# A change to a kernel

A Trainium2 kernel in Tile for eight cores. Each change is traced through the code before it is run; then its result is given, and at the end why.

## The inputs

From the reference program:

~~~python
kernel_name = 'mk_conv_preact_d1_conv_nchw128_fff1d3'
_drawn_inputs = setup_float32
def setup_float32(seed: int = 0):
    np.random.seed(seed)
    _w = jnp.asarray
    def _rec_inputs():
        import jax
        import jax.numpy as jnp
        _gk = jax.random.key(0)
        x = -0.0003972 + 0.9999 * jax.random.normal(jax.random.fold_in(_gk, 1), (64, 128, 64, 25), jnp.float32)
        return x
    x = _rec_inputs()
    def _L0_conv_setup():
        import jax, jax.numpy as jnp
        import numpy as np
        N_HEAD = 8
        key = jax.random.key(0)
        ks = jax.random.split(key, 5)
        N, C, T, V = (64, 128, 64, 25)
        x = jax.random.normal(ks[0], (N, C, T, V), dtype=jnp.float32)
        Wa = jax.random.normal(ks[1], (C, C), dtype=jnp.float32) * (1.0 / np.sqrt(C))
        ba = jax.random.normal(ks[2], (C,), dtype=jnp.float32) * 0.01
        Wp = jax.random.normal(ks[3], (C, C), dtype=jnp.float32) * (1.0 / np.sqrt(C))
        bp = jax.random.normal(ks[4], (C,), dtype=jnp.float32) * 0.01
        temp = jnp.ones((N_HEAD, 1), dtype=jnp.float32)
        denom_bias = jnp.zeros((N_HEAD, 1, 1), dtype=jnp.float32)
        return {'x': x, 'Wa': Wa, 'ba': ba, 'Wp': Wp, 'bp': bp, 'temp': temp, 'denom_bias': denom_bias}
    _L0_conv_all = _L0_conv_setup()
    _L0_conv_in = {k: v for k, v in _L0_conv_all.items() if k in ('Wa', 'ba', 'Wp', 'bp', 'temp', 'denom_bias', )}
    del _L0_conv_all
    return {
        "x": x,
        "L0_conv_Wa": _L0_conv_in["Wa"],
        "L0_conv_ba": _L0_conv_in["ba"],
        "L0_conv_Wp": _L0_conv_in["Wp"],
        "L0_conv_bp": _L0_conv_in["bp"],
        "L0_conv_temp": _L0_conv_in["temp"],
        "L0_conv_denom_bias": _L0_conv_in["denom_bias"],
    }
def setup_float32(seed=0):
    import zlib
    import numpy as np
    out = dict(_drawn_inputs(seed))
    spreads = {'L0_conv_temp': (1.0, 0.6), 'L0_conv_denom_bias': (0.0, 2.0)}
    factors = {'L0_conv_Wa': 25.622, 'L0_conv_ba': 200.0, 'L0_conv_Wp': 25.876, 'L0_conv_bp': 8.0}
    for name, (base, spread) in spreads.items():
        noise = np.random.default_rng([zlib.crc32(name.encode()), seed]).standard_normal(out[name].shape)
        drawn = base * np.exp(spread * noise) if base else spread * noise
        out[name] = jnp.asarray(drawn.astype(out[name].dtype))
    for name, factor in factors.items():
        out[name] = (out[name] * factor).astype(out[name].dtype)
    return out
def setup_inputs():
    return {k: jnp.asarray(v).astype(jnp.bfloat16) for k, v in setup_float32(0).items()}
~~~

## The kernel

This version passes the check below. Parts that the changes do not touch are left out, as marked.

~~~python
import numpy as np
import ml_dtypes
from concourse import mybir, bass
from concourse.libnrt import PhysicalAddress, get_dma_mask_from_physical, logical_to_physical_core_id
BF = mybir.dt.bfloat16
F32 = mybir.dt.float32
F16 = mybir.dt.float16
A = mybir.AluOpType
AF = mybir.ActivationFunctionType
AX = mybir.AxisListType.X
EPS_DEN = 1e-8
NB = 13
T = 1600
HALF = [(0, 6), (6, 13)]
LO = [0, 768]
LEN = [768, 832]
RING = 3
PERIOD = 232.9
CHOICE = dict(
    xn='20111000', sqA='22012110', evA='11010010', sqB='00221101', evB='11001000', cr='01000001', sq1='11010101',
    q='10010011', prA='11011000', prB='00000000', pr0='10101111', qT='00010000', cr2='11101110', yA='00001000',
    fA='01001000', gA='00000000', yB='01010000', fB='11110000', gB='00100100')
FIRST = dict(
    bn0=621.5, bn1=930.9, bn2=-96.4, bn3=337.2, f0=-10.9, f1=686.7, f2=-103.4, f3=550.2, f4=-628.1, xn=-22.6,
    WA=-548.5, wA=-244.0, sqA=73.4, TA=454.9, evA=-419.5, WB=-431.9, wB=-28.4, sqB=62.9, TB=84.0, evB=-41.4,
    triA=-249.9, sumA=-130.7, sumB=-177.5, split=-132.4, turn=220.9, cr=-145.3, carA=-21.5, triB=-196.9,
    carB=168.3, lnA=102.2, invA=327.9, mulA=657.0, lnB=5.4, invB=-563.0, mulB=215.3, lgA=393.8, lgB=-131.8,
    sq1=361.5, max0=-347.6, max1=180.6, max2=399.6, max3=22.3, e=-434.6, q=74.7, C=-55.7, d=173.9, lnd=8.1,
    prA=246.9, prB=102.1, pr0=442.3, q2=890.9, qt=400.3, qT=-182.2, triA2=-107.1, sumA2=88.0, sumB2=313.1,
    split2=-255.0, turn2=-147.0, cr2=-24.8, carA2=-263.4, triB2=-60.5, carB2=125.2, ldA=20.7, selA=334.9,
    rA=-461.2, yA=5.1, oA=-308.7, fA=-676.5, gA=-20.0, ldB=-189.3, selB=459.8, rB=-637.2, yB=192.3, oB=84.5,
    fB=396.3, gB=848.5, X=42.3, wait=344.4, N=-286.4, XA=247.3, XB=115.0)
LAG = 0.2
class Plan:
    def __init__(self, pools):
        self.jobs, self.names, self.pools = [], {}, dict(pools)
    def add(self, name, engine, time, after, run, take=None, give=None, at=0.0, rank=0.0):
        kind, s = name.rsplit(".", 1)
        options = engine if isinstance(engine, dict) else {engine: time}
        engine = list(options)[int(CHOICE.get(kind, "0" * 8)[int(s)])]
        job = dict(name=name, kind=kind, engine=engine, time=options[engine], run=run, take=take, options=options,
                   give=give, at=at, rank=rank, after=[self.names[a] for a in after if a in self.names], users=[])
        for a in job["after"]:
            a["users"].append(job)
        self.jobs.append(job)
        self.names[name] = job
    def order(self):
        tail = {}
        for job in reversed(self.jobs):
            tail[job["name"]] = job["time"] + max([tail[u["name"]] + LAG for u in job["users"]], default=0.0)
        key = lambda job: job["rank"] + FIRST.get(job["kind"], -tail[job["name"]])
        free = dict(self.pools)
        engine_free = {}
        left = list(self.jobs)
        done, now, placed, gives = {}, 0.0, [], []
        while left:
            for t, kind in [g for g in gives if g[0] <= now]:
                free[kind] += 1
            gives = [g for g in gives if g[0] > now]
            moved, next_time = False, float("inf")
            for job in sorted(left, key=key):
                if any(a["name"] not in done for a in job["after"]):
                    continue
                engine = job["engine"]
                ready = max([job["at"], engine_free.get(engine, 0.0)] + [
                    done[a["name"]][0] + (LAG if done[a["name"]][1] != engine else 0.06) for a in job["after"]])
                if ready > now + 1e-9:
                    next_time = min(next_time, ready)
                    continue
                if job["take"] and not free[job["take"]]:
                    continue
                if job["take"]:
                    free[job["take"]] -= 1
                end = now + job["time"]
                engine_free[engine] = end
                done[job["name"]] = (end, engine)
                if job["give"]:
                    gives.append((end + LAG, job["give"]))
                placed.append((now, job, engine))
                left.remove(job)
                moved = True
                break
            if not moved:
                next_time = min([next_time] + [g[0] for g in gives])
                assert next_time < float("inf"), [job["name"] for job in left[:9]]
                now = next_time
        return placed
def input_shard_spec():
    return {"x": (("core_a", "core_b", "hbm"), None, None, None)}
def blk_tokens(b):
    return (1472, 1600) if b == 12 else (128 * b, 128 * b + 128)
def const_bf16():
    i = np.arange(128)
    eye = np.eye(128)
    tri = (i[:, None] <= i[None, :]).astype(np.float32)
    late = (i[:, None] >= 64).astype(np.float32)
    head = (i[:, None] // 16 == np.arange(8)[None, :]).astype(np.float32)
    cols = [eye, tri, tri * late, np.ones((128, 128)), np.ones((128, 128)) * late, head]
    return np.concatenate(cols, axis=1).astype(ml_dtypes.bfloat16)
def const_carry():
    cm = np.zeros((128, T), np.float32)
    t = np.arange(T)
    for k in range(12):
        cm[k] = cm[32 + k] = t >= 128 * (k + 1)
    return cm.astype(ml_dtypes.bfloat16)
def const_select():
    m = np.zeros((NB + 1, 8, NB, 8, 16), np.float32)
    for b in range(NB):
        for h in range(8):
            m[b, h, b, h] = -1.0
            m[NB, h, b, h] = 1.0
    return m.reshape(112, NB * 128).astype(np.float16)
def const_f32():
    i = np.arange(128)
    eye = np.eye(128)
    avg = (i[:, None] // 4 == i[None, :] // 4) * 0.25
    return np.concatenate([eye, avg, np.ones((128, 128))], axis=1).astype(np.float32)
def kernel(tc, ins, outs):
    nc = tc.nc
    ctx = nc.allow_low_precision(reason="bf16 operands of fp32 accumulations")
    with ctx:
        _kernel(tc, nc, ins, outs)
def _kernel(tc, nc, ins, outs):
    V, S, G, PE = nc.vector, nc.scalar, nc.gpsimd, nc.tensor
# ... lines 125 to 130 left out
    with tc.sbuf_pool(name="const", bufs=1) as cp, \
# ... lines 132 to 136 left out
        xs = [cp.tile([128, T], BF, name=f"x{s}") for s in range(8)]
        land = [lp.tile([128, 7, T], BF, name=f"land{k}") for k in range(RING)]
        cb = cp.tile([128, 5 * 128 + 8], BF, name="cb")
        cf = cp.tile([128, 384], F32, name="cf")
        cm = cp.tile([128, T], BF, name="cm")
        sel = cp.tile([112, NB, 128], F16, name="sel")
        wa_n = cp.tile([128, 128], BF, name="wa_n")
        wp_n = cp.tile([128, 128], BF, name="wp_n")
        vec = cp.tile([128, 2], BF, name="vec")
        tmpb = cp.tile([128, 8], BF, name="tmpb")
# ... lines 147 to 159 left out
        eye, tri, tri12, ones, ones64 = (cb[:, 128 * k:128 * k + 128] for k in range(5))
        eyef, avgf, onesf = (cf[:, 128 * k:128 * k + 128] for k in range(3))
        waT = cp.tile([128, 128], BF, name="waT")
        wpT = cp.tile([128, 128], BF, name="wpT")
        tb = cp.tile([128, 8], BF, name="tb")
        bias = cp.tile([128, 2], F32, name="bias")
        t0 = smp.tile([128, 1024], BF, name="T", tag="s")
        PE.transpose(t0[:, 0:128], wa_n[:], eye)
        PE.transpose(t0[:, 128:256], wp_n[:], eye)
        V.tensor_copy(out=waT[:], in_=t0[:, 0:128])
        V.tensor_scalar(out=wpT[:], in0=t0[:, 128:256], scalar1=-1.0, scalar2=None, op0=A.mult)
        V.tensor_tensor(out=tb[:], in0=tmpb[:], in1=cb[:, 640:648], op=A.mult)
        V.tensor_copy(out=bias[:, 1:2], in_=vec[:, 1:2])
        s0 = smp.tile([128, 512], F32, name="sm", tag="s")
        PE.matmul(s0[:, 0:1], lhsT=waT[:], rhs=vec[:, 1:2], start=True, stop=True)
        V.tensor_tensor(out=bias[:, 0:1], in0=vec[:, 0:1], in1=s0[:, 0:1], op=A.subtract)
        crs = [cp.tile([128, 128], BF, name=f"cr{k}") for k in range(4)]
        hls = [cp.tile([128, 44], BF, name=f"hl{k}") for k in range(4)]
        for c in crs + hls:
            V.memset(c[:], 0.0)
        eyeh = cp.tile([128, 128], F16, name="eyeh")
        V.tensor_copy(out=eyeh[:], in_=eye)
        def copy(engine, out, in_):
            if engine == "act":
                S.activation(out=out, in_=in_, func=AF.Identity)
            else:
                V.tensor_copy(out=out, in_=in_)
        epsb = cp.tile([128, 1], F32, name="epsb")
        V.memset(epsb[:], 1e-5)
        tinyb = cp.tile([128, 1], F32, name="tinyb")
        V.memset(tinyb[:], 1e-18)
        mvs = cp.tile([128, 8, 2], F32, name="mvs")
        rs = cp.tile([128, 2, 8], F32, name="rs")
        qs = [cp.tile([128, NB + 1, 8], F32, name=f"q{k}") for k in range(3)]
        for q in qs:
            V.memset(q[:, NB], 0.0)
        SL = [slice(LO[h], LO[h] + LEN[h]) for h in range(2)]
        ENG = dict(dve=V, pool=G, act=S)
        plan = Plan(dict(big=3, s=2))
        def add_stats(s):
            t = {}
            for k in range(4):
                def run(engine, k=k):
                    if k == 0:
                        t["st"] = wp.tile([128, 4, 6], F32, name="st", bufs=3)
                    V.bn_stats(out=t["st"][:, k], in_=xs[s][:, 400 * k:400 * k + 400])
                    if k == 3:
                        V.bn_aggr(out=mvs[:, s], in_=t["st"][:])
                plan.add(f"bn{k}.{s}", "dve", 0.485 + 0.1 * (k == 3), [f"bn{k - 1}.{s}"] if k else [], run,
                         at=1.4 + 0.3 * k if s == 0 else 4.0 + 1.25 * s, rank=PERIOD * s)
        def add_norm(a, z):
            n = z - a
            mean, var = mvs[:, a:z, 0], mvs[:, a:z, 1]
            t = {}
            def f0(engine):
                m2 = t["m2"] = wp.tile([128, 6], F32, name="m2")
                V.tensor_tensor(out=m2[:, 0:n], in0=mean, in1=mean, op=A.mult)
                V.tensor_tensor(out=var, in0=var, in1=m2[:, 0:n], op=A.add)
            def f1(engine):
                p = t["p"] = smp.tile([128, 512], F32, name="avg", tag="s")
                PE.matmul(p[:, 0:2 * n], lhsT=avgf, rhs=mvs[:, a:z].rearrange("p s k -> p (s k)"),
                          start=True, stop=True)
            def f2(engine):
                m2, g = t["m2"], wp.tile([128, 6, 2], F32, name="g")
                t["g"] = g
                V.tensor_copy(out=g[:, 0:n].rearrange("p s k -> p (s k)"), in_=t["p"][:, 0:2 * n])
                V.tensor_tensor(out=m2[:, 0:n], in0=g[:, 0:n, 0], in1=g[:, 0:n, 0], op=A.mult)
                V.tensor_tensor(out=m2[:, 0:n], in0=g[:, 0:n, 1], in1=m2[:, 0:n], op=A.subtract)
            def f3(engine):
                m2 = t["m2"]
                S.activation(out=m2[:, 0:n], in_=m2[:, 0:n], func=AF.Ln, bias=epsb[:])
                S.activation(out=rs[:, 0, a:z], in_=m2[:, 0:n], func=AF.Exp, scale=-0.5)
            def f4(engine):
                m2, g = t["m2"], t["g"]
                V.tensor_tensor(out=m2[:, 0:n], in0=g[:, 0:n, 0], in1=rs[:, 0, a:z], op=A.mult)
                V.tensor_scalar(out=rs[:, 1, a:z], in0=m2[:, 0:n], scalar1=-1.0, scalar2=bias[:, 1:2],
                                op0=A.mult, op1=A.add)
            last = [f"bn3.{s}" for s in range(a, z)]
            r = PERIOD * a
            plan.add(f"f0.{a}", "dve", 0.33, last, f0, rank=r)
            plan.add(f"f1.{a}", "pe", 0.1, [f"f0.{a}"], f1, take="s", rank=r)
            plan.add(f"f2.{a}", "dve", 0.46, [f"f1.{a}"], f2, give="s", rank=r)
            plan.add(f"f3.{a}", "act", 0.43, [f"f2.{a}"], f3, rank=r)
            for s in range(a, z):
                plan.add(f"f4.{s}", "dve", 0.33 if s == a else 0.001, [f"f3.{a}"], f4 if s == a else lambda engine: None,
                         rank=r)
        def add_sample(s):
            t = {}
            r = PERIOD * s
            b_of = [range(*HALF[h]) for h in range(2)]
            def add(name, engine, time, after, run, **kw):
                plan.add(f"{name}.{s}", engine, time, [a if "." in a else f"{a}.{s}" for a in after], run, rank=r, **kw)
            def before(k, *names):
                return [f"{n}.{s - k}" for n in names]
            def pad(p):
                return [p[:, c0:min(c0 + 512, 1024)] for c0 in (0, 512)]
            def xn(engine):
                t["xn"] = wp.tile([128, T], BF, name="xn", bufs=5)
# ... lines 258 to 261 left out
                    ENG[engine].tensor_scalar(out=t["xn"][:], in0=xs[s][:], scalar1=rs[:, 0, s:s + 1],
                                              scalar2=rs[:, 1, s:s + 1], op0=A.mult, op1=A.add)
            add("xn", dict(pool=1.65, dve=0.65, act=1.6), 0, ["f4"] + before(5, "oA", "oB"), xn)
            def wmat(h):
                def run(engine):
                    p = t["w", h] = bigp.tile([128, 1024], F32, name="big")
                    for c0 in range(0, LEN[h], 512):
                        n = min(512, LEN[h] - c0)
                        a = LO[h] + c0
                        PE.matmul(p[:, c0:c0 + n], lhsT=waT[:], rhs=t["xn"][:, a:a + n], start=True, stop=True)
                return run
            def wout(h):
                def run(engine):
                    if "w" not in t:
                        t["w"] = wp.tile([128, T], BF, name="w", bufs=4)
                    S.activation(out=t["w"][:, SL[h]], in_=t["w", h][:, 0:LEN[h]], func=AF.Identity, bias=bias[:, 0:1])
                return run
            def square(h):
                def run(engine):
                    if "sq" not in t:
                        t["sq"] = wp.tile([128, T], BF, name="sq", bufs=3)
                    w = t["w"][:, SL[h]]
                    if engine == "act":
                        S.activation(out=t["sq"][:, SL[h]], in_=w, func=AF.Square)
                    else:
                        ENG[engine].tensor_tensor(out=t["sq"][:, SL[h]], in0=w, in1=w, op=A.mult)
                return run
            def transposes(h):
                def run(engine):
                    tp = t["T", h] = smp.tile([128, 1024], BF, name="T", tag="s")
                    for b in b_of[h]:
                        a, z = blk_tokens(b)
                        c0 = 128 * (b - HALF[h][0])
                        PE.transpose(tp[:, c0:c0 + 128], t["sq"][:, a:z], eye)
                return run
            def evacuate(h):
                def run(engine):
                    if "sqT" not in t:
                        t["sqT"] = wp.tile([128, NB, 128], BF, name="sqT")
                    b0, b1 = HALF[h]
                    src = t["T", h][:, 0:128 * (b1 - b0)].rearrange("p (b c) -> p b c", c=128)
                    copy(engine, t["sqT"][:, b0:b1], src)
                return run
            for h, H in enumerate("AB"):
                add("W" + H, "pe", 0.42, ["xn"], wmat(h), take="big")
                add("w" + H, "act", (0.79, 0.84)[h], ["W" + H] + before(4, "yA", "yB"), wout(h), give="big")
                add("sq" + H, dict(pool=(1.6, 1.72)[h], dve=(0.47, 0.5)[h], act=(0.84, 0.9)[h]), 0, ["w" + H] + before(3, "mulA", "mulB"),
                    square(h))
                add("T" + H, "pe", 0.44, ["sq" + H], transposes(h), take="s")
                add("ev" + H, dict(dve=(0.47, 0.53)[h], act=(0.69, 0.8)[h]), 0, ["T" + H] + before(2, "triA", "sumB", "triB", "sq1"),
                    evacuate(h), give="s")
            def first_half(key):
                def run(engine):
                    p = t[key, 0] = bigp.tile([128, 1024], F32, name="big")
                    for b in b_of[0]:
                        PE.matmul(p[:, 128 * b:128 * b + 128], lhsT=t[key][:, b], rhs=tri, start=b % 4 == 0, stop=False,
                                  skip_group_check=True)
                return run
            def sums(key, h):
                def run(engine):
                    for b in range(6 * h, 6 * h + 6):
                        PE.matmul(t[key, 0][:, 1008 + b:1009 + b], lhsT=t[key][:, b], rhs=ones[:, 0:1], start=False,
                                  stop=False, skip_group_check=True)
                return run
            def split(key, hl):
                def run(engine):
                    sums = t[key, 0][:, 1008:1020]
                    V.tensor_copy(out=hl[:, 0:12], in_=sums)
                    V.tensor_tensor(out=hl[:, 32:44], in0=sums, in1=hl[:, 0:12], op=A.subtract)
                return run
            def turn_sums(key, hl):
                def run(engine):
                    PE.matmul(t[key, 0][0:44, 768:896], lhsT=hl[:], rhs=eye, start=False, stop=False,
                              skip_group_check=True)
                return run
            def copy_sums(key, cr):
                def run(engine):
                    copy(engine, cr[0:44, :], t[key, 0][0:44, 768:896])
                return run
            def second_half(key):
                def run(engine):
                    p = t[key, 1] = bigp.tile([128, 1024], F32, name="big")
                    for b in b_of[1]:
                        c0 = 128 * (b - 6)
                        w = 64 if b == 12 else 128
                        m = tri12[:, 64:128] if b == 12 else tri
                        PE.matmul(p[:, c0:c0 + w], lhsT=t[key][:, b], rhs=m, start=c0 % 512 == 0, stop=False,
                                  skip_group_check=True)
                return run
            def carry(key, cr, h):
                def run(engine):
                    for c0 in range(0, LEN[h], 512):
                        w = min(512, LEN[h] - c0)
                        PE.matmul(t[key, h][:, c0:c0 + w], lhsT=cr[:], rhs=cm[:, LO[h] + c0:LO[h] + c0 + w],
                                  start=False, stop=True, skip_group_check=True)
                return run
            def add_cumsum(key, u, k, inA, inB):
                add("triA" + u, "pe", 0.4, inA, first_half(key), take="big")
                add("sumA" + u, "pe", 0.16, ["triA" + u], sums(key, 0))
                add("sumB" + u, "pe", 0.16, ["sumA" + u] + inB, sums(key, 1))
                add("split" + u, "dve", 0.3, ["sumB" + u] + before(2, "turn" + u), split(key, hls[k]))
                add("turn" + u, "pe", 0.12, ["split" + u], turn_sums(key, hls[k]))
                add("cr" + u, dict(dve=0.2, act=0.17), 0, ["turn" + u] + before(2, "carA" + u, "carB" + u),
                    copy_sums(key, crs[k]))
                add("carA" + u, "pe", 0.4, ["cr" + u], carry(key, crs[k], 0))
                add("triB" + u, "pe", 0.45, inB, second_half(key), take="big")
                add("carB" + u, "pe", 0.43, ["cr" + u, "triB" + u], carry(key, crs[k], 1))
            add_cumsum("sqT", "", 2 * (s % 2), ["evA"], ["evB"])
            def log(h):
                def run(engine):
                    t["l", h] = wp.tile([128, 832], F32, name="l")
                    S.activation(out=t["l", h][:, 0:LEN[h]], in_=t["sqT", h][:, 0:LEN[h]], func=AF.Ln, bias=tinyb[:])
                return run
            def inverse(h):
                def run(engine):
                    if "ratio" not in t:
                        t["ratio"] = wp.tile([128, T], BF, name="ratio")
                    S.activation(out=t["ratio"][:, SL[h]], in_=t["l", h][:, 0:LEN[h]], func=AF.Exp, scale=-1.0)
                return run
            def ratio(h):
                def run(engine):
                    x = t["ratio"][:, SL[h]]
                    V.tensor_scalar(out=x, in0=x, scalar1=1e12, scalar2=None, op0=A.min)
                    V.tensor_tensor(out=x, in0=x, in1=t["sq"][:, SL[h]], op=A.mult)
                return run
            def logits(h):
                def run(engine):
                    if h == 0:
                        t["sm"] = smp.tile([128, 512], F32, name="sm", tag="s")
                    for b in b_of[h]:
                        a, z = blk_tokens(b)
                        PE.matmul(t["sm"][:, 8 * b:8 * b + 8], lhsT=t["ratio"][:, a:z], rhs=tb[:], start=b == 0,
                                  stop=False, skip_group_check=True)
                return run
            for h, H in enumerate("AB"):
                add("ln" + H, "act", 0.84, ["car" + H], log(h), give="big")
                add("inv" + H, "act", 0.79, ["ln" + H] + before(2, "lgA", "lgB"), inverse(h))
                add("mul" + H, "dve", (0.87, 0.92)[h], ["inv" + H], ratio(h))
            add("lgA", "pe", 0.15, ["mulA", "mulB"], logits(0), take="s")
            add("lgB", "pe", 0.18, ["lgA"], logits(1))
            def plus1(engine):
                t["sq1"] = wp.tile([128, NB, 128], BF, name="sq1")
                ENG[engine].tensor_scalar(out=t["sq1"][:].rearrange("p b c -> p (b c)"),
                                          in0=t["sqT"][:].rearrange("p b c -> p (b c)"),
                                          scalar1=1.0, scalar2=1.0, op0=A.mult, op1=A.add)
            add("sq1", dict(dve=0.5, pool=1.7), 0, ["evA", "evB"] + before(2, "prA", "prB"), plus1)
            def max0(engine):
                t["mx"] = wp.tile([128, 8], BF, name="mx")
                V.tensor_reduce(out=t["mx"][:], in_=t["sm"][:, 0:104].rearrange("p (b h) -> p h b", h=8), axis=AX, op=A.max)
            def max1(engine):
                PE.matmul(t["sm"][0:8, 256:384], lhsT=t["mx"][:], rhs=eye, start=False, stop=False,
                          skip_group_check=True)
            def max2(engine):
                m8 = wp.tile([8, 1], F32, name="m8")
                t["dg"] = wp.tile([8, 8], BF, name="dg")
                V.tensor_reduce(out=m8[:], in_=t["sm"][0:8, 256:384], axis=AX, op=A.max)
                V.tensor_scalar(out=t["dg"][:], in0=eye[0:8, 0:8], scalar1=m8[:], scalar2=-1.0, op0=A.mult, op1=A.mult)
            def max3(engine):
                PE.matmul(t["sm"][:, 0:104].rearrange("p (b h) -> p b h", h=8), lhsT=ones[0:8, :],
                          rhs=t["dg"][:].unsqueeze(1).to_broadcast([8, NB, 8]), start=False, stop=True,
                          skip_group_check=True)
            def expo(engine):
                t["e"] = wp.tile([128, NB, 8], BF, name="e", bufs=3)
                S.activation(out=t["e"][:].rearrange("p b h -> p (b h)"), in_=t["sm"][:, 0:104], func=AF.Exp)
            def copy_q(engine):
                copy(engine, qs[s % 3][:, 0:NB].rearrange("p b h -> p (b h)"), t["sm"][:, 0:104])
            def total_e(engine):
                p = t["C"] = smp.tile([128, 512], F32, name="C", tag="s")
# ... lines 430 to 436 left out
            def denominators(engine):
                c = t["C"][:, 0:112].rearrange("p (b h) -> p b h", h=8)
                t["ez"] = wp.tile([128, 8], F32, name="ez")
                t["d"] = wp.tile([128, 14, 8], F32, name="d")
                V.tensor_scalar(out=t["ez"][:], in0=c[:, 13], scalar1=EPS_DEN, scalar2=None, op0=A.mult)
                V.tensor_tensor(out=t["d"][:], in0=c, in1=t["ez"][:].unsqueeze(1).to_broadcast([128, 14, 8]), op=A.add)
            def log_d(engine):
                S.activation(out=t["d"][:], in_=t["d"][:], func=AF.Ln)
            add("max0", "dve", 0.18, ["lgB"], max0)
            add("max1", "pe", 0.12, ["max0"], max1)
            add("max2", "dve", 0.46, ["max1"], max2)
            add("max3", "pe", 0.06, ["max2"], max3)
            add("e", "act", 0.16, ["max3"] + before(3, "prA", "prB"), expo)
            add("q", dict(dve=0.18, act=0.2), 0, ["max3", "e"] + before(3, "qt"), copy_q, give="s")
            add("C", "pe", 0.69, ["e"], total_e, take="s")
            add("d", "dve", 0.39, ["C"], denominators, give="s")
            add("lnd", "act", 0.19, ["d"], log_d)
            def products(h):
                def run(engine):
                    if "pr" not in t:
                        t["pr"] = wp.tile([128, NB, 128], BF, name="pr")
                    b0, b1 = HALF[h]
                    n = 8 * (b1 - b0)
                    e = t["e"][:, b0:b1].rearrange("p b h -> p (b h)").unsqueeze(2).to_broadcast([128, n, 16])
                    ENG[engine].tensor_tensor(out=t["pr"][:, b0:b1].rearrange("p b (h d) -> p (b h) d", d=16),
                                              in0=t["sq1"][:, b0:b1].rearrange("p b (h d) -> p (b h) d", d=16),
                                              in1=e, op=A.mult)
                return run
            def plus_eps(engine):
                first = t["pr"][0:1, 0].rearrange("p (h d) -> p h d", d=16)
                ENG[engine].tensor_tensor(out=first, in0=first,
                                          in1=t["ez"][0:1].unsqueeze(2).to_broadcast([1, 8, 16]), op=A.add)
            add("prA", dict(pool=1.42, dve=0.87), 0, ["e", "sq1"] + before(2, "triA2", "triB2", "sumB2"), products(0))
            add("prB", dict(pool=1.64, dve=1.0), 0, ["prA"], products(1))
            add("pr0", dict(pool=0.35, dve=0.2), 0, ["prA", "d"], plus_eps)
            def exponent(engine):
                t["q2"] = wp.tile([128, NB + 1, 8], F16, name="q2")
                V.scalar_tensor_tensor(out=t["q2"][:], in0=qs[s % 3][:], scalar=-1000.0, in1=t["d"][:], op0=A.max,
                                       op1=A.add)
            def turn_q(engine):
                t["qt"] = smp.tile([128, 512], F32, name="qt", tag="s")
                PE.matmul(t["qt"][0:112, 0:128], lhsT=t["q2"][:].rearrange("p b h -> p (b h)"), rhs=eyeh[:], start=True,
                          stop=True)
            def copy_qT(engine):
                t["qT"] = wp.tile([112, 128], F16, name="qT")
                copy(engine, t["qT"][:], t["qt"][0:112, 0:128])
# ... lines 483 to 486 left out
            def log_den(h):
                def run(engine):
                    p = t["pr", h][:, 0:LEN[h]]
                    S.activation(out=p, in_=p, func=AF.Ln)
                return run
            def select(h):
                def run(engine):
                    for b in b_of[h]:
                        c0 = 128 * (b - HALF[h][0])
                        n = 64 if b == 12 else 128
                        PE.matmul(t["pr", h][:, c0:c0 + n], lhsT=sel[:, b], rhs=t["qT"][:, 128 - n:128], start=False,
                                  stop=True, skip_group_check=True)
                return run
            def weight(h):
                def run(engine):
                    t["r", h] = wp.tile([128, 832], BF, name="r2")
                    S.activation(out=t["r", h][:, 0:LEN[h]], in_=t["pr", h][:, 0:LEN[h]], func=AF.Exp, scale=-1.0)
                return run
            def value(h):
                def run(engine):
                    if "y" not in t:
                        t["y"] = wp.tile([128, T], BF, name="y")
                    ENG[engine].tensor_tensor(out=t["y"][:, SL[h]], in0=t["r", h][:, 0:LEN[h]], in1=t["w"][:, SL[h]], op=A.mult)
                return run
            def project(h):
                def run(engine):
                    o = t["o", h] = bigp.tile([128, 1024], F32, name="big")
                    for c0 in range(0, LEN[h], 512):
                        n = min(512, LEN[h] - c0)
                        a = LO[h] + c0
                        PE.matmul(o[:, c0:c0 + n], lhsT=eye, rhs=t["xn"][:, a:a + n], start=True, stop=False)
                        PE.matmul(o[:, c0:c0 + n], lhsT=wpT[:], rhs=t["y"][:, a:a + n], start=False, stop=True)
                return run
            def final(h):
                def run(engine):
                    if engine == "act":
                        t["o2", h] = wp.tile([128, 832], BF, name="o2")
                        S.activation(out=t["o2", h][:, 0:LEN[h]], in_=t["o", h][:, 0:LEN[h]], func=AF.Relu)
                    else:
                        V.scalar_tensor_tensor(out=xs[s][:, SL[h]], in0=t["o", h][:, 0:LEN[h]], scalar=0.0,
                                               in1=xs[s][:, SL[h]], op0=A.max, op1=A.add)
                return run
            def residual(h):
                def run(engine):
                    if ("o2", h) in t:
                        x = xs[s][:, SL[h]]
                        ENG[engine].tensor_tensor(out=x, in0=t["o2", h][:, 0:LEN[h]], in1=x, op=A.add)
# ... lines 534 to 548 left out
        def send(cc, s, h):
# ... lines 550 to 553 left out
            for arm in tc.SwitchCoreId([mybir.EngineType.Pool, mybir.EngineType.SP], n=128):
# ... lines 555 to 570 left out
                else:
                    if s >= RING and not h:
                        cc.wait_inc(free[s - RING], count(0, rank), acquire_for_writing=[place[:, rank - 1]],
                                    block_collective=True)
                    cc.remote_dma(place[:, rank - 1, cols], xs[s][:, cols], remote_sem=sems[rank - 1],
# ... lines 576 to 588 left out
~~~

## The check

Each version is built for the chip and then run in the instruction-level simulator with its race detector on. The run must end, and the outputs must be finite and agree with the reference within bounds. A version can fail by a data race, a semaphore race, a deadlock, NaN or inf, wrong values, a read of memory that it has not written, or a refusal by the build. The simulator fills memory that was never written with NaN and refuses most reads of bytes that still belong to an earlier tile. Tile gives a tile its slot at its first write; tiles of one tag take their slots in the order in which the code first writes them, while other ready work may be reordered; a deadlock over slots is found when the kernel is built.

## Change 1, to the kernel above

~~~diff
--- before.py
+++ after.py
@@ -15,40 +15,65 @@
 LO = [0, 768]
 LEN = [768, 832]
 RING = 3
-PERIOD = 232.9
 CHOICE = dict(
-    xn='20111000', sqA='22012110', evA='11010010', sqB='00221101', evB='11001000', cr='01000001', sq1='11010101',
-    q='10010011', prA='11011000', prB='00000000', pr0='10101111', qT='00010000', cr2='11101110', yA='00001000',
-    fA='01001000', gA='00000000', yB='01010000', fB='11110000', gB='00100100')
-FIRST = dict(
-    bn0=621.5, bn1=930.9, bn2=-96.4, bn3=337.2, f0=-10.9, f1=686.7, f2=-103.4, f3=550.2, f4=-628.1, xn=-22.6,
-    WA=-548.5, wA=-244.0, sqA=73.4, TA=454.9, evA=-419.5, WB=-431.9, wB=-28.4, sqB=62.9, TB=84.0, evB=-41.4,
-    triA=-249.9, sumA=-130.7, sumB=-177.5, split=-132.4, turn=220.9, cr=-145.3, carA=-21.5, triB=-196.9,
-    carB=168.3, lnA=102.2, invA=327.9, mulA=657.0, lnB=5.4, invB=-563.0, mulB=215.3, lgA=393.8, lgB=-131.8,
-    sq1=361.5, max0=-347.6, max1=180.6, max2=399.6, max3=22.3, e=-434.6, q=74.7, C=-55.7, d=173.9, lnd=8.1,
-    prA=246.9, prB=102.1, pr0=442.3, q2=890.9, qt=400.3, qT=-182.2, triA2=-107.1, sumA2=88.0, sumB2=313.1,
-    split2=-255.0, turn2=-147.0, cr2=-24.8, carA2=-263.4, triB2=-60.5, carB2=125.2, ldA=20.7, selA=334.9,
-    rA=-461.2, yA=5.1, oA=-308.7, fA=-676.5, gA=-20.0, ldB=-189.3, selB=459.8, rB=-637.2, yB=192.3, oB=84.5,
-    fB=396.3, gB=848.5, X=42.3, wait=344.4, N=-286.4, XA=247.3, XB=115.0)
+    xn='10101011', sqA='12120112', evA='11110000', sqB='10000011', evB='11000000', sumA='11000000',
+    sumB='11100001', cr='11001110', q='10000101', s1A='10000111', s1B='11111111', prA='00100110', prB='00000000',
+    pr0='10011101', qT='00110000', sumA2='00000010', sumB2='00010000', cr2='01111101', yA='10001100',
+    fA='01000000', gA='00001001', yB='00010000', fB='01000100', gB='10010000')
+PLACE = dict(
+    bn0=(0, 8, 15, 27, 31, 37, 56, 63), bn1=(1, 9, 19, 35, 58, 52, 59, 85), bn2=(2, 11, 39, 42, 61, 83, 76, 94),
+    bn3=(3, 13, 46, 50, 71, 92, 78, 100), f0={0: 4, 1: 18, 2: 106}, f1={0: 5, 1: 20, 2: 110},
+    f2={0: 6, 1: 23, 2: 114}, f3={0: 7, 1: 26, 2: 122}, f4=(10, 30, 127, 129, 130, 132, 131, 133),
+    xn=(12, 33, 134, 135, 140, 228, 255, 356), WA=(14, 55, 141, 153, 167, 297, 399, 436),
+    WB=(16, 44, 144, 185, 162, 254, 358, 411), wA=(17, 68, 147, 156, 177, 314, 405, 442),
+    wB=(21, 49, 151, 191, 172, 274, 363, 418), sqA=(22, 75, 152, 166, 215, 322, 410, 449),
+    TA=(24, 80, 157, 182, 230, 326, 417, 455), sqB=(25, 54, 158, 203, 196, 281, 370, 425),
+    evA=(28, 82, 161, 186, 235, 331, 420, 471), TB=(29, 62, 169, 218, 204, 296, 375, 431),
+    evB=(32, 66, 174, 222, 209, 299, 384, 438), triA=(34, 87, 173, 208, 259, 360, 429, 494),
+    sumA=(36, 93, 176, 212, 267, 369, 432, 496), triB=(38, 69, 179, 234, 262, 365, 423, 468),
+    sumB=(40, 73, 183, 237, 266, 368, 430, 474), s1A=(41, 90, 164, 195, 282, 335, 424, 477),
+    turn=(43, 95, 188, 241, 271, 374, 435, 501), cr=(45, 96, 190, 243, 272, 378, 439, 504),
+    s1B=(47, 70, 223, 238, 273, 328, 392, 456), carA=(48, 99, 197, 245, 276, 379, 441, 506),
+    carB=(51, 102, 194, 247, 279, 383, 459, 511), lnA=(53, 103, 200, 249, 280, 385, 445, 510),
+    lnB=(57, 108, 198, 253, 288, 388, 461, 519), invA=(60, 115, 211, 268, 293, 393, 454, 515),
+    invB=(64, 119, 206, 261, 300, 400, 466, 526), mulA=(65, 120, 219, 277, 303, 402, 463, 523),
+    mulB=(67, 124, 213, 269, 310, 406, 478, 531), lgA=(72, 136, 224, 284, 315, 412, 482, 534),
+    lgB=(74, 138, 226, 287, 319, 414, 483, 536), max0=(77, 143, 229, 290, 323, 416, 485, 538),
+    max1=(79, 146, 233, 291, 338, 422, 487, 539), max2=(81, 150, 240, 295, 345, 427, 490, 542),
+    max3=(84, 154, 244, 301, 352, 434, 492, 544), e=(86, 165, 246, 305, 362, 437, 495, 546),
+    q=(88, 170, 251, 309, 367, 440, 499, 549), prA=(89, 168, 252, 307, 372, 443, 500, 550),
+    C=(91, 175, 256, 308, 366, 444, 502, 553), d=(97, 180, 260, 313, 373, 448, 507, 558),
+    prB=(98, 181, 257, 316, 380, 447, 505, 554), lnd=(101, 184, 264, 330, 376, 453, 513, 561),
+    pr0=(104, 193, 265, 318, 387, 450, 514, 559), q2=(105, 187, 275, 334, 382, 467, 517, 563),
+    triA2=(107, 202, 289, 321, 390, 465, 522, 564), qt=(109, 189, 278, 340, 389, 472, 524, 566),
+    sumA2=(111, 205, 292, 325, 397, 469, 525, 567), triB2=(112, 199, 283, 329, 394, 460, 516, 562),
+    qT=(113, 192, 285, 342, 395, 475, 527, 568), sumB2=(116, 201, 286, 333, 401, 470, 520, 565),
+    turn2=(117, 207, 294, 337, 403, 473, 528, 569), cr2=(118, 210, 298, 341, 404, 476, 529, 570),
+    carB2=(121, 214, 304, 343, 408, 479, 530, 572), carA2=(123, 216, 302, 346, 407, 480, 532, 571),
+    ldB=(125, 217, 311, 347, 413, 481, 533, 574), ldA=(126, 220, 306, 349, 409, 484, 535, 573),
+    selB=(128, 221, 317, 350, 419, 486, 537, 577), rB=(137, 225, 324, 353, 426, 488, 540, 578),
+    selA=(139, 227, 312, 354, 415, 489, 541, 575), rA=(142, 231, 320, 359, 421, 491, 543, 576),
+    yB=(145, 232, 336, 361, 433, 493, 545, 581), oB=(148, 236, 348, 386, 446, 498, 547, 582),
+    yA=(149, 239, 327, 364, 428, 497, 548, 579), fB=(155, 242, 351, 391, 452, 503, 552, 584),
+    oA=(159, 250, 332, 371, 451, 508, 551, 580), gB=(160, 248, 355, 396, 458, 509, 556, 587),
+    fA=(163, 258, 339, 377, 457, 512, 555, 583), gA=(171, 263, 344, 381, 462, 518, 557, 585),
+    X={0: 178, 1: 270, 2: 357, 3: 398, 4: 464, 5: 521, 6: 560}, XA={7: 586}, XB={7: 588})
 LAG = 0.2
 class Plan:
     def __init__(self, pools):
         self.jobs, self.names, self.pools = [], {}, dict(pools)
-    def add(self, name, engine, time, after, run, take=None, give=None, at=0.0, rank=0.0):
+    def add(self, name, engine, time, after, run, take=None, give=None, at=0.0):
         kind, s = name.rsplit(".", 1)
         options = engine if isinstance(engine, dict) else {engine: time}
         engine = list(options)[int(CHOICE.get(kind, "0" * 8)[int(s)])]
-        job = dict(name=name, kind=kind, engine=engine, time=options[engine], run=run, take=take, options=options,
-                   give=give, at=at, rank=rank, after=[self.names[a] for a in after if a in self.names], users=[])
+        job = dict(name=name, kind=kind, engine=engine, time=options[engine], run=run, take=(take or "").split(), options=options,
+                   give=(give or "").split(), at=at, after=[self.names[a] for a in after if a in self.names], users=[])
         for a in job["after"]:
             a["users"].append(job)
         self.jobs.append(job)
         self.names[name] = job
     def order(self):
-        tail = {}
-        for job in reversed(self.jobs):
-            tail[job["name"]] = job["time"] + max([tail[u["name"]] + LAG for u in job["users"]], default=0.0)
-        key = lambda job: job["rank"] + FIRST.get(job["kind"], -tail[job["name"]])
+        key = lambda job: PLACE[job["kind"]][int(job["name"].rsplit(".", 1)[1])]
         free = dict(self.pools)
         engine_free = {}
         left = list(self.jobs)
@@ -67,15 +92,14 @@
                 if ready > now + 1e-9:
                     next_time = min(next_time, ready)
                     continue
-                if job["take"] and not free[job["take"]]:
+                if not all(free[kind] for kind in job["take"]):
                     continue
-                if job["take"]:
-                    free[job["take"]] -= 1
+                for kind in job["take"]:
+                    free[kind] -= 1
                 end = now + job["time"]
                 engine_free[engine] = end
                 done[job["name"]] = (end, engine)
-                if job["give"]:
-                    gives.append((end + LAG, job["give"]))
+                gives += [(end + LAG, kind) for kind in job["give"]]
                 placed.append((now, job, engine))
                 left.remove(job)
                 moved = True
@@ -101,7 +125,7 @@
     cm = np.zeros((128, T), np.float32)
     t = np.arange(T)
     for k in range(12):
-        cm[k] = cm[32 + k] = t >= 128 * (k + 1)
+        cm[k] = t >= 128 * (k + 1)
     return cm.astype(ml_dtypes.bfloat16)
 def const_select():
     m = np.zeros((NB + 1, 8, NB, 8, 16), np.float32)
@@ -174,8 +198,8 @@
         PE.matmul(s0[:, 0:1], lhsT=waT[:], rhs=vec[:, 1:2], start=True, stop=True)
         V.tensor_tensor(out=bias[:, 0:1], in0=vec[:, 0:1], in1=s0[:, 0:1], op=A.subtract)
         crs = [cp.tile([128, 128], BF, name=f"cr{k}") for k in range(4)]
-        hls = [cp.tile([128, 44], BF, name=f"hl{k}") for k in range(4)]
-        for c in crs + hls:
+        tots = [cp.tile([128, 12], BF, name=f"tot{k}") for k in range(4)]
+        for c in crs:
             V.memset(c[:], 0.0)
         eyeh = cp.tile([128, 128], F16, name="eyeh")
         V.tensor_copy(out=eyeh[:], in_=eye)
@@ -195,18 +219,18 @@
             V.memset(q[:, NB], 0.0)
         SL = [slice(LO[h], LO[h] + LEN[h]) for h in range(2)]
         ENG = dict(dve=V, pool=G, act=S)
-        plan = Plan(dict(big=3, s=2))
+        plan = Plan(dict(big=3, s=2, open=1))
         def add_stats(s):
             t = {}
             for k in range(4):
                 def run(engine, k=k):
                     if k == 0:
-                        t["st"] = wp.tile([128, 4, 6], F32, name="st", bufs=3)
+                        t["st"] = wp.tile([128, 4, 6], F32, name="st", bufs=8)
                     V.bn_stats(out=t["st"][:, k], in_=xs[s][:, 400 * k:400 * k + 400])
                     if k == 3:
                         V.bn_aggr(out=mvs[:, s], in_=t["st"][:])
                 plan.add(f"bn{k}.{s}", "dve", 0.485 + 0.1 * (k == 3), [f"bn{k - 1}.{s}"] if k else [], run,
-                         at=1.4 + 0.3 * k if s == 0 else 4.0 + 1.25 * s, rank=PERIOD * s)
+                         at=1.4 + 0.3 * k if s == 0 else 4.0 + 1.25 * s)
         def add_norm(a, z):
             n = z - a
             mean, var = mvs[:, a:z, 0], mvs[:, a:z, 1]
@@ -235,20 +259,17 @@
                 V.tensor_scalar(out=rs[:, 1, a:z], in0=m2[:, 0:n], scalar1=-1.0, scalar2=bias[:, 1:2],
                                 op0=A.mult, op1=A.add)
             last = [f"bn3.{s}" for s in range(a, z)]
-            r = PERIOD * a
-            plan.add(f"f0.{a}", "dve", 0.33, last, f0, rank=r)
-            plan.add(f"f1.{a}", "pe", 0.1, [f"f0.{a}"], f1, take="s", rank=r)
-            plan.add(f"f2.{a}", "dve", 0.46, [f"f1.{a}"], f2, give="s", rank=r)
-            plan.add(f"f3.{a}", "act", 0.43, [f"f2.{a}"], f3, rank=r)
+            plan.add(f"f0.{a}", "dve", 0.33, last, f0)
+            plan.add(f"f1.{a}", "pe", 0.1, [f"f0.{a}"], f1, take="s")
+            plan.add(f"f2.{a}", "dve", 0.46, [f"f1.{a}"], f2, give="s")
+            plan.add(f"f3.{a}", "act", 0.43, [f"f2.{a}"], f3)
             for s in range(a, z):
-                plan.add(f"f4.{s}", "dve", 0.33 if s == a else 0.001, [f"f3.{a}"], f4 if s == a else lambda engine: None,
-                         rank=r)
+                plan.add(f"f4.{s}", "dve", 0.33 if s == a else 0.001, [f"f3.{a}"], f4 if s == a else lambda engine: None)
         def add_sample(s):
             t = {}
-            r = PERIOD * s
             b_of = [range(*HALF[h]) for h in range(2)]
             def add(name, engine, time, after, run, **kw):
-                plan.add(f"{name}.{s}", engine, time, [a if "." in a else f"{a}.{s}" for a in after], run, rank=r, **kw)
+                plan.add(f"{name}.{s}", engine, time, [a if "." in a else f"{a}.{s}" for a in after], run, **kw)
             def before(k, *names):
                 return [f"{n}.{s - k}" for n in names]
             def pad(p):
@@ -297,7 +318,7 @@
             def evacuate(h):
                 def run(engine):
                     if "sqT" not in t:
-                        t["sqT"] = wp.tile([128, NB, 128], BF, name="sqT")
+                        t["sqT"] = wp.tile([128, NB, 128], BF, name="sqT", bufs=3)
                     b0, b1 = HALF[h]
                     src = t["T", h][:, 0:128 * (b1 - b0)].rearrange("p (b c) -> p b c", c=128)
                     copy(engine, t["sqT"][:, b0:b1], src)
@@ -307,8 +328,8 @@
                 add("w" + H, "act", (0.79, 0.84)[h], ["W" + H] + before(4, "yA", "yB"), wout(h), give="big")
                 add("sq" + H, dict(pool=(1.6, 1.72)[h], dve=(0.47, 0.5)[h], act=(0.84, 0.9)[h]), 0, ["w" + H] + before(3, "mulA", "mulB"),
                     square(h))
-                add("T" + H, "pe", 0.44, ["sq" + H], transposes(h), take="s")
-                add("ev" + H, dict(dve=(0.47, 0.53)[h], act=(0.69, 0.8)[h]), 0, ["T" + H] + before(2, "triA", "sumB", "triB", "sq1"),
+                add("T" + H, "pe", 0.44, ["sq" + H] + before(3, "triA", "triB", "prA", "prB"), transposes(h), take="s")
+                add("ev" + H, dict(dve=(0.47, 0.53)[h], act=(0.69, 0.8)[h]), 0, ["T" + H] + before(3, "triA", "triB", "prA", "prB"),
                     evacuate(h), give="s")
             def first_half(key):
                 def run(engine):
@@ -317,26 +338,20 @@
                         PE.matmul(p[:, 128 * b:128 * b + 128], lhsT=t[key][:, b], rhs=tri, start=b % 4 == 0, stop=False,
                                   skip_group_check=True)
                 return run
-            def sums(key, h):
-                def run(engine):
-                    for b in range(6 * h, 6 * h + 6):
-                        PE.matmul(t[key, 0][:, 1008 + b:1009 + b], lhsT=t[key][:, b], rhs=ones[:, 0:1], start=False,
-                                  stop=False, skip_group_check=True)
-                return run
-            def split(key, hl):
-                def run(engine):
-                    sums = t[key, 0][:, 1008:1020]
-                    V.tensor_copy(out=hl[:, 0:12], in_=sums)
-                    V.tensor_tensor(out=hl[:, 32:44], in0=sums, in1=hl[:, 0:12], op=A.subtract)
-                return run
-            def turn_sums(key, hl):
-                def run(engine):
-                    PE.matmul(t[key, 0][0:44, 768:896], lhsT=hl[:], rhs=eye, start=False, stop=False,
+            def sums(key, tot, h):
+                def run(engine):
+                    n = (6, 6)[h]
+                    src = t[key, h][:, 0:128 * n].rearrange("p (b t) -> p b t", t=128)[:, :, 127]
+                    copy(engine, tot[:, 6 * h:6 * h + n], src)
+                return run
+            def turn_sums(key, tot):
+                def run(engine):
+                    PE.matmul(t[key, 0][0:12, 768:896], lhsT=tot[:], rhs=eye, start=False, stop=False,
                               skip_group_check=True)
                 return run
             def copy_sums(key, cr):
                 def run(engine):
-                    copy(engine, cr[0:44, :], t[key, 0][0:44, 768:896])
+                    copy(engine, cr[0:12, :], t[key, 0][0:12, 768:896])
                 return run
             def second_half(key):
                 def run(engine):
@@ -356,16 +371,16 @@
                                   start=False, stop=True, skip_group_check=True)
                 return run
             def add_cumsum(key, u, k, inA, inB):
-                add("triA" + u, "pe", 0.4, inA, first_half(key), take="big")
-                add("sumA" + u, "pe", 0.16, ["triA" + u], sums(key, 0))
-                add("sumB" + u, "pe", 0.16, ["sumA" + u] + inB, sums(key, 1))
-                add("split" + u, "dve", 0.3, ["sumB" + u] + before(2, "turn" + u), split(key, hls[k]))
-                add("turn" + u, "pe", 0.12, ["split" + u], turn_sums(key, hls[k]))
+                small = dict(dve=0.08, act=0.17)
+                add("triA" + u, "pe", 0.4, inA, first_half(key), take="big open")
+                add("sumA" + u, small, 0, ["triA" + u] + before(2, "turn" + u), sums(key, tots[k], 0))
+                add("triB" + u, "pe", 0.45, inB, second_half(key), take="big", give="open")
+                add("sumB" + u, small, 0, ["triB" + u] + before(2, "turn" + u), sums(key, tots[k], 1))
+                add("turn" + u, "pe", 0.12, ["sumA" + u, "sumB" + u], turn_sums(key, tots[k]))
                 add("cr" + u, dict(dve=0.2, act=0.17), 0, ["turn" + u] + before(2, "carA" + u, "carB" + u),
                     copy_sums(key, crs[k]))
                 add("carA" + u, "pe", 0.4, ["cr" + u], carry(key, crs[k], 0))
-                add("triB" + u, "pe", 0.45, inB, second_half(key), take="big")
-                add("carB" + u, "pe", 0.43, ["cr" + u, "triB" + u], carry(key, crs[k], 1))
+                add("carB" + u, "pe", 0.43, ["cr" + u], carry(key, crs[k], 1))
             add_cumsum("sqT", "", 2 * (s % 2), ["evA"], ["evB"])
             def log(h):
                 def run(engine):
@@ -399,12 +414,6 @@
                 add("mul" + H, "dve", (0.87, 0.92)[h], ["inv" + H], ratio(h))
             add("lgA", "pe", 0.15, ["mulA", "mulB"], logits(0), take="s")
             add("lgB", "pe", 0.18, ["lgA"], logits(1))
-            def plus1(engine):
-                t["sq1"] = wp.tile([128, NB, 128], BF, name="sq1")
-                ENG[engine].tensor_scalar(out=t["sq1"][:].rearrange("p b c -> p (b c)"),
-                                          in0=t["sqT"][:].rearrange("p b c -> p (b c)"),
-                                          scalar1=1.0, scalar2=1.0, op0=A.mult, op1=A.add)
-            add("sq1", dict(dve=0.5, pool=1.7), 0, ["evA", "evB"] + before(2, "prA", "prB"), plus1)
             def max0(engine):
                 t["mx"] = wp.tile([128, 8], BF, name="mx")
                 V.tensor_reduce(out=t["mx"][:], in_=t["sm"][:, 0:104].rearrange("p (b h) -> p h b", h=8), axis=AX, op=A.max)
@@ -451,6 +460,16 @@
             add("C", "pe", 0.69, ["e"], total_e, take="s")
             add("d", "dve", 0.39, ["C"], denominators, give="s")
             add("lnd", "act", 0.19, ["d"], log_d)
+            def plus1(h):
+                def run(engine):
+                    if plan.names[f"pr{'AB'[h]}.{s}"]["engine"] == "pool":
+                        if "sq1" not in t:
+                            t["sq1"] = wp.tile([128, NB, 128], BF, name="sq1")
+                        b0, b1 = HALF[h]
+                        ENG[engine].tensor_scalar(out=t["sq1"][:, b0:b1].rearrange("p b c -> p (b c)"),
+                                                  in0=t["sqT"][:, b0:b1].rearrange("p b c -> p (b c)"),
+                                                  scalar1=1.0, scalar2=1.0, op0=A.mult, op1=A.add)
+                return run
             def products(h):
                 def run(engine):
                     if "pr" not in t:
@@ -458,15 +477,24 @@
                     b0, b1 = HALF[h]
                     n = 8 * (b1 - b0)
                     e = t["e"][:, b0:b1].rearrange("p b h -> p (b h)").unsqueeze(2).to_broadcast([128, n, 16])
-                    ENG[engine].tensor_tensor(out=t["pr"][:, b0:b1].rearrange("p b (h d) -> p (b h) d", d=16),
-                                              in0=t["sq1"][:, b0:b1].rearrange("p b (h d) -> p (b h) d", d=16),
-                                              in1=e, op=A.mult)
+                    out = t["pr"][:, b0:b1].rearrange("p b (h d) -> p (b h) d", d=16)
+                    if engine == "pool":
+                        G.tensor_tensor(out=out, in0=t["sq1"][:, b0:b1].rearrange("p b (h d) -> p (b h) d", d=16),
+                                        in1=e, op=A.mult)
+                    else:
+                        V.scalar_tensor_tensor(out=out, in0=t["sqT"][:, b0:b1].rearrange("p b (h d) -> p (b h) d", d=16),
+                                               scalar=1.0, in1=e, op0=A.add, op1=A.mult)
                 return run
             def plus_eps(engine):
                 first = t["pr"][0:1, 0].rearrange("p (h d) -> p h d", d=16)
                 ENG[engine].tensor_tensor(out=first, in0=first,
                                           in1=t["ez"][0:1].unsqueeze(2).to_broadcast([1, 8, 16]), op=A.add)
-            add("prA", dict(pool=1.42, dve=0.87), 0, ["e", "sq1"] + before(2, "triA2", "triB2", "sumB2"), products(0))
+            engine = {H: ("pool", "dve")[int(CHOICE["pr" + H][s])] for H in "AB"}
+            for h, H in enumerate("AB"):
+                on = engine[H] == "pool"
+                add("s1" + H, dict(dve=0.27 * on, pool=(0.72, 0.83)[h] * on), 0, ["ev" + H] + before(2, "prA", "prB"),
+                    plus1(h))
+            add("prA", dict(pool=1.42, dve=0.87), 0, ["e", "s1A", "s1B"] + before(2, "triA2", "triB2"), products(0))
             add("prB", dict(pool=1.64, dve=1.0), 0, ["prA"], products(1))
             add("pr0", dict(pool=0.35, dve=0.2), 0, ["prA", "d"], plus_eps)
             def exponent(engine):
~~~

### Trace

1. The hunks, in order.
 - `PERIOD` and `FIRST` go, `PLACE` arrives, and `CHOICE` is redrawn with `sumA`, `sumB`, `s1A`, `s1B`, `sumA2`, `sumB2`.
 - `Plan` takes lists of resources, and its key is `PLACE`.
 - `const_carry` fills rows 0..11 only.
 - `hls` [128,44] becomes `tots` [128,12] with no memset.
 - The plan gains `open=1`.
 - `st` gets 8 buffers and `sqT` gets 3.
 - `rank` arguments go.
 - `T` and `ev` wait on sample s-3.
 - `sums` becomes a strided PSUM copy, `split` disappears, and `turn_sums`/`copy_sums` shrink to 12 rows.
 - `add_cumsum` is reordered.
 - `plus1` is split by half and made conditional, and `products` gains a fused Vector form.

2. Keys. `PLACE[job["kind"]][int(...)]` has no default, so is every kind present? All printed jobs have entries: bn0..3, f0..f4, xn, W, w, sq, T, ev, both cumsums, ln..lg, max0..3, e, q, C, d, lnd, s1, pr, q2, qt, qT, ld, sel, r, y, o, f, g. Tuples hold eight numbers. f0..f3 have 0, 1, 2, matching norms starting at those samples, and `m2` of width 6 fits 2..7. X has 0..6, with XA and XB for 7. The adds of X are left out, so `wait` and `N` of the old table cannot be matched to jobs. The places end at 588, which suits a list drawn from a whole plan.

3. Resources. `(take or "").split()` turns None into an empty list, and "big open" into two names, both in `free`. All are tested before any is decremented. Gives are appended with the same `LAG`. This closes.

4. Totals. `src = t[key, h][:, 0:128 * n]...[:, :, 127]` with n=6. For h=0 these are columns 127, 255, ..., 767, where blocks 0..5 lie at 128*b. For h=1, blocks 6..11 lie at 128*(b-6), giving columns 127..767 again. Column 127 of `tri` is 1 for every i<=127, so each is a whole block total. Block 12 sits at 768..831 and is not read; its total is not needed. `sumA` writes `tot` 0:6 and `sumB` 6:12, so all 12 columns exist before `turn`, which is after both. The missing memset is therefore harmless.

5. Must the totals be read before the carry is added? `carA` and `carB` come after `cr`, `cr` after `turn`, `turn` after `sumA` and `sumB`. The carries write the same PSUM columns later, and Tile orders those accesses. The hardware allows the read of an open accumulation when synchronised, as the Trainium skill's PSUM page states.

6. PSUM bits of `turn`. `t[key, 0]` is 1024 fp32, two banks. Block 4 has start true (4%4==0) and clears the second bank on all quadrants; blocks 4 and 5 set columns 512..767. `turn` writes rows 0..11, columns 768..895, start=False, bits clear, so it overwrites. Columns 1008..1019 are now unused. The PSUM page says bits are set for a whole quadrant, but no later matmul touches 768..895 of this tile; `carA` ends at column 767. Shape: lhsT [128,12], rhs [128,128], out [12,128], and out[m,n] = tot[n,m]. `copy_sums` reads exactly these rows.

7. Carry matmul. lhsT `cr` is [128,128], memset once, with rows 0..11 rewritten. `cm` row k is t >= 128(k+1). Token 128 gets k=0; token 768 gets k=0..5; token 1536 gets all twelve. Rows 32..43 are now zero in both operands. This is consistent.

8. Precision. The low half is gone: each total is rounded to bf16, at most about 0.2 to 0.4 percent. Does a subtraction magnify it? The terms are squares or (1+sq)*e, all positive, so a sum keeps that relative error. In the first cumsum it enters `ratio`, from token 128 on, where a typical ratio is a hundredth or less, so a logit moves very little. In the second it enters through Ln and Exp(-1), a relative error in `r`, which is itself stored as bf16. The product with `wpT` then sees an error comparable to the existing roundings. The bounds are not printed, but nothing amplifies it.

9. Big slots. Could triA holders starve triB? `triA` takes "big open" and `triB` gives "open", so one tile awaits its partner at a time. W is freed by w and o by f, without another big slot. After `triB` the chain sum, turn, cr, car, ln takes none; for the second cumsum `sel` also needs `qT`, which uses only s slots. The greedy order places each take after the matching give, and the last reader is still `ln` (or `r`, whose add is left out). `sumB` reads before `carB`, hence before `lnB`.

10. s slots. `ev` waits on sample s-3's tri and pr; `T` carries the same waits before taking a slot, so it cannot hold one while blocked on them. `sm` is freed by `q` and `C` by `d`. No cycle appears.

11. `sqT`, three slots. Readers are triA, triB, s1A, s1B and prA on Vector. `ev` of s waits triA, triB, prA, prB of s-3, and prA waits both s1 jobs. First writes: 28, 66, 161, 186, 209, 299, 384, 438, in sample order. Closed by `before(3, "triA", "triB", "prA", "prB")`.

12. `sq1`: is every byte read written? prA is '00100110', so samples 2, 5, 6 use Vector and read `sqT`; for these s1A does nothing. prB is all pool, so s1B always writes blocks 6..12. For sample 3, s1A (195) writes 0..5 and s1B (238) 6..12, and prA (307) waits for both. In sample 2 prB reads only blocks 6..12. No unwritten read.

13. First writes of `sq1`, however, run 0, 1, 3 (195), 2 (223), 4 (273). Does this close a slot cycle? The pool's depth is on a left-out line; take two, as `before(2, ...)` suggests. Sample 3 takes the slot of 0, whose prB is 98. Sample 2 takes that of 1, whose prB is 181. Sample 4 waits prB.2 (257), so a slot is free then. Tile allocates from free slots, so 4 need not await prB.3 (316). Later: 328 after prB.3 at 316, 392 after 380, 456 after 447.

14. Fused product. `V.scalar_tensor_tensor` has in0 bf16 [128,48,16], in1 `e` broadcast with step 0, scalar an immediate, computing (sqT+1)*e. Both inputs are SBUF tiles starting at partition 0, so the quadrant hang in the Trainium skill's VectorE page does not arise. The Pool form touches SBUF only. The local dictionary `engine` does not disturb the run functions, which have their own parameter.

15. Other rings under the new order. `st`: bn0.6 is 56 while older ones are open; 8 buffers hold all. `l`: lnA.3 (249) follows invA.2 (211). `r2`: rB.3 (353) follows yB.2 (336). `pr`: prA.2 (252) follows triA2.0 and triB2.0 by dependency. `y`: yA.2 (327) follows oA.0 (159). `tot`: sums wait turn of s-2.

16. Space. `sqT` adds 3328 bytes and `st` 480, less 256 for hl; the printed large tiles at depth two come to roughly 196 KB against 208 KiB, not within 5 KiB.

17. Weighing. No fault is found. The riskiest new access is `sums` reading column 127 of an open accumulation in place of a separate ones-matmul; it closes with `["sumA" + u, "sumB" + u]` on `turn`, ahead of the carries. What remains is the bf16 totals against unseen bounds and the out-of-order first write of `sq1`. The forecast is that the version passes.

Verdict before the run: it passes the check (chance of passing: 84 in 100).

### Result

The version passed the check.

## Why change 1 passed

A near version deadlocked:

~~~text
concourse.bass_interp.DeadlockException: Deadlock detected!
Tile st_282 (needed by I-283, InstBNStats from kernel.py::229) is waiting for a slot of tag 'st' (without tag= or offset=, a tile's tag is its name) of pool 'work' (bufs=3); all of that tag's slots are held by st_224, st_254, st_268.
If the tiles on a line above must be live at the same time, raise bufs= for their tag or give some of them another tag.
Core 0, ins I-292, InstBNStats from kernel.py::229 deadlocked waiting for instruction I-283, InstBNStats from kernel.py::229 to start in instruction I-292
[cut]
~~~

From that version to this one:

~~~diff
--- before.py
+++ after.py
@@ -226,5 +226,5 @@
                 def run(engine, k=k):
                     if k == 0:
-                        t["st"] = wp.tile([128, 4, 6], F32, name="st", bufs=3)
+                        t["st"] = wp.tile([128, 4, 6], F32, name="st", bufs=8)
                     V.bn_stats(out=t["st"][:, k], in_=xs[s][:, 400 * k:400 * k + 400])
                     if k == 3:
~~~

The rule is in the message: a tile needing a slot waits until one of its tag's holders is released. `st` is first written when k == 0 and last read by `bn_aggr` when k == 3; all four jobs of a sample run on Vector, which issues in order.

Taking the `PLACE` numbers as the order, bn0 starts at 15, 27, 31, 37 for samples 2 to 5, while bn3 of samples 2, 3, 4 comes at 46, 50, 71. At 37 three tiles are open and a fourth is wanted. With `bufs=3` bn0.5 waits for a slot that only a later Vector job can free.

The message fits: `st_282` waits while `st_224`, `st_254` and `st_268` hold all slots, and I-292 waits for I-283 to start. That these tiles are samples 5 and 2, 3, 4 is likely; the message gives no sample numbers.

`name="st", bufs=8` gives each of the eight samples its own slot. The most open at once is four: samples 2 to 5, later 4 to 7.

In the kernel before the change `bufs=3` sufficed: bn1 of a sample (930.9) sorts behind bn0 of the next one but ahead of bn0 two samples on (621.5 + 2 × 232.9 = 1087.3), and bn2 and bn3 (-96.4, 337.2) sort ahead of both once they are ready, so no more than three samples are open at once.

On a chip. No chip run of this version is shown, and a pass in the simulator leaves that open.

The trace in hindsight. The forecast was right. 

Step 15 decided it: `st`: "bn0.6 is 56 while older ones are open; 8 buffers hold all". Recounted, samples 4 and 5 are open at 56, and the tighter place is 37, where the fourth tile is wanted. The last step ranked the column-127 read as riskiest; that read also held.

The pass settles step 8's bf16 totals against the unseen bounds, and step 13's out-of-order `sq1` writes (195 before 223). Step 13's depth of two and step 16's total rested on a guessed pool depth. Step 2's adds of X and step 9's add for `r` are on left-out lines.

To carry over. When a change replaces the order in which jobs are issued, count for each tag how many tiles lie between first write and last read at once, and compare that with `bufs`; on one engine whose order is fixed, as by `manual_schedule`, one tile too many deadlocks if every release comes later on that engine.
